# Graph attention layer with pair scores, softmax, aggregation and residual output

A Trainium2 kernel in raw Bass, and a series of changes to it. Each change is traced through the code, then its result is given.

The kernel takes tokens in supertiles of four 128-row tiles and runs one instruction program per engine. The Tensor engine multiplies operands split into fp16 high and low parts into eight PSUM banks: the pair products, the scores, the GCN tiles, the aggregation and the output projection. The Scalar engine takes high parts and exponentials. The Vector engine takes low parts, row terms, masks, softmax steps and residual additions, while the Pool engine and the DMA queues prepare and move operands. A hand-unrolled second round precedes loops over the remaining supertiles, and explicit semaphores, counted per tile, chunk or supertile, order every buffer and bank that two engines share.

## The inputs

The reference program's inputs, by name, type and shape:

~~~text
x: float32 [128, 64, 384]
adj: int32 [128, 64, 64]
L0_gnn_dep_emb_table: float32 [45, 64]
L0_gnn_W1_w: float32 [448, 384]
L0_gnn_W1_b: float32 [384]
L0_gnn_W2_w: float32 [448, 384]
L0_gnn_W2_b: float32 [384]
L0_gnn_gcn_w: float32 [384, 384]
L0_gnn_gcn_b: float32 [384]
L0_gnn_Wo_w: float32 [384, 384]
L0_gnn_Wo_b: float32 [384]
~~~

## The kernel

This version passes the check below. Parts that the changes do not touch are left out, as marked.

~~~python
import concourse.bass as bass
from concourse import mybir
from contextlib import ExitStack
def gnn_layer_program(nc, x, adj, emb, W1, b1, W2, b2, gcn_w, gcn_b, Wo, bo, out):
    f32, f16, i32 = mybir.dt.float32, mybir.dt.float16, mybir.dt.int32
    ALU, ACT, AX = mybir.AluOpType, mybir.ActivationFunctionType, mybir.AxisListType
    P = 128
    GRAPHS, S, D = x.shape
    NT, DE = emb.shape
    DC = D // P
    KT = 4
    GT = P // S
    N = KT * P
    HALF = GRAPHS // GT // 2
    NSUP = GRAPHS * S // N
    EDGE = 1
    EPS = 1e-5
    HIDDEN = 2.0 ** 100
    H_SCALE = 2.0 ** 10
    W_TOP = 2.0 ** 13
    PROJ = 2.0 ** -18
    A_SCALE = 2.0 ** 14
    Z_DOWN = 2.0 ** -14
    Y_SCALE = H_SCALE * PROJ
    S_SCALE = Y_SCALE * H_SCALE
    TINY = 2.0 ** -40
    EXP_MASK = 0x7F800000
    EXP_FLIP = 254 << 23
    COEF_STEPS = 20
    ROOT_SEED = float(0x5f3759df)
    TYPED = range(EDGE + 1, NT)
# ... lines 32 to 35 left out
    with ctx:
        def sb(name, shape, dt=f32):
            return ctx.enter_context(nc.sbuf_tensor(name, shape, dt))
        def sem(name):
            return ctx.enter_context(nc.semaphore(name))
# ... lines 41 to 82 left out
        def wider(slot):
            return x_all[:, slot, :, :].rearrange("p k d -> p (k d)")[:, 0:DC * (D + 1)]\
                   .rearrange("p (c e) -> p c e", c=DC)
# ... lines 86 to 128 left out
        QUARTER = HALF * S // 2
# ... lines 130 to 138 left out
        ty_types = ty_misc[:, DC * P + 2 * KT * S:DC * P + 3 * KT * S].bitcast(i32)\
                   .rearrange("p (k j) -> p k j", k=KT)
        ty_emb = sb("ty_emb", [NT, DE])
        ty_embT = sb("ty_embT", [DE + 1, NT])
        ty_pT = sb("ty_pT", [P, DC, NT])
        ty_qT = sb("ty_qT", [P, DC, NT])
        ty_pqT = sb("ty_pqT", [P, DC, NT])
        ty_vec = x_all[:, NSUP - 9, 0, 0:2 * DC * NT].rearrange("p (v c n) -> p v c n", v=2, c=DC)
        ty_pq = sb("ty_pq", [P, NT])
        ty_value = sb("ty_value", [P, NT])
        ty_row = x_all[:, NSUP - 9, 1, 0:KT * NT].rearrange("p (k n) -> p k n", k=KT)
        ty_stats6 = sb("ty_stats6", [P, KT, 6])
        ty_ln_mul = sb("ty_ln_mul", [P, KT])[:, :]
        ty_ln_add = sb("ty_ln_add", [P, KT])[:, :]
        bank = [ctx.enter_context(nc.psum_tensor(f"bank{i}", [P, 512], f32)) for i in range(8)]
        G_BANK, Z_BANK, HG_BANK, O_BANK = (0, 1, 2), (3, 4, 5), (0, 1, 2, 0), (3, 4, 5, 2)
        LAST_Z_BANK = (0, 1, 6)
        EARLY_BANK = ((3, 4, 5), (1, 2, 3))
        FIRST_HG_BANK = (3, 4, 5, 7)
        WARM_UP = 10
        EARLY_WIDE = 2
        SPREAD, BOUND = 64, 2 * DC
        HALF_TILES = 2
        NORM_ROWS, NORM_WIDE = slice(0, 2 * P), slice(2 * P, 2 * P + 2)
        score_bank = bank[6][:, :].rearrange("p (k g j) -> p k g j", k=KT, g=GT)
        attT_bank = bank[7][:, :].bitcast(f16)[:, 0:N].rearrange("p (k g i) -> p k g i", k=KT, g=GT)
        scores = bank[7][:, N // 2:N].rearrange("p (k j) -> p k j", k=KT)
        early_bank = [[bank[b][:, :].rearrange("p (k t) -> p k t", k=KT) for b in banks] for banks in EARLY_BANK]
        g_bank = [bank[b][:, :].rearrange("p (q i) -> p q i", i=S) for b in G_BANK]
        pq_bank, pair_bank = (bank[b][:, :].rearrange("p (n w) -> p n w", w=SPREAD) for b in (6, 7))
        names = """score_copied summed masked hg_moved attT_copied attT_cleared ident16_made weighted
            att_high att_spread_made att_cleared attT_landed w1_loaded w2_loaded dep_loaded gcn_loaded wo_loaded bo_loaded adj_loaded
            adj_rest_loaded gcn_b_loaded x_loaded ident_zeroed e_one e_loaded ident_made ones_made
# ... lines 172 to 195 left out
        LAST = NSUP - 1
        SC_M, SC_WO, SC_GCN = 0, 1, 2
        WO_NORM, GCN_NORM = 0, 1
        MOVES = 16 * 2 * GT
        def hg_banks(s):
            return FIRST_HG_BANK if isinstance(s, int) and s == 0 else HG_BANK
        def normal_terms(s):
            return (third_mul, third_add) if isinstance(s, int) and s == 2 else (ln_mul, ln_add)
        def typed(eng):
            eng.wait_ge(types_known, 1)
            return eng.If(eng.value_load(has_types[0:1, 0:1], min_val=0, max_val=1))
        @block.sync
        def _(sp):
            def load_x(s):
                sp.dma_start(x_all[:, s, :, :], x_rows[s, :, :, :]).then_inc(x1_loaded if s == 1 else x_loaded, 16)
            def store_out(s):
                sp.wait_ge(o_added, KT * (s + 1))
                sp.dma_start(out_rows[s, :, :, :], x_all[:, s, :, :]).then_inc(stored, 16)
# ... lines 214 to 218 left out
            def transpose_attention(s):
                sp.wait_ge(att_ready, s + 1)
                sp.wait_ge(att_spread_made, GT * s)
                sp.wait_ge(att_cleared, 1)
                sp.wait_ge(z_done, DC * s)
                sp.dma_start_transpose(attT_all[:, :, :, :, :].rearrange("p k b g i -> p (k b) (g i)"),
                                       att_all[:, :, :, :, :].rearrange("p k b g i -> p (k b g i)"))\
                  .then_inc(attT_landed, 16)
            def move_hg(s):
                sp.wait_ge(hg_split, KT * (s + 1))
                if not isinstance(s, int) or s >= 1:
                    sp.wait_ge(z_done, DC * s)
                for g in range(GT):
                    rows = slice(g * S, (g + 1) * S)
                    sp.dma_start(hg_parts[0:S, :, g, :], hg_lo[rows, :, :]).then_inc(hg_moved, 16)
                    sp.dma_start(hg_parts[S:2 * S, :, g, :], hg_hi[rows, :, :]).then_inc(hg_moved, 16)
            def move_last_hg():
                def move_part(lanes, part, tiles):
                    for g in range(GT):
                        sp.dma_start(hg_parts[lanes, tiles, g, :], part[g * S:(g + 1) * S, tiles, :])                          .then_inc(hg_moved, 16)
                sp.wait_ge(z_done, DC * LAST)
                sp.wait_ge(hg_split, KT * LAST + 2)
                move_part(slice(0, S), hg_lo, slice(0, 2))
# ... lines 242 to 257 left out
            with typed(sp):
                sp.dma_start(ty_emb[:, :], emb).then_inc(ty_emb_loaded, 16)
                with sp.Fori(0, NSUP) as s:
                    sp.wait_ge(ty_free, s + 1)
                    sp.dma_start(ty_x, x_rows[s, :, :, :]).then_inc(ty_loaded, 16)
                    sp.dma_start(ty_types, adj_rows[:, bass.ds(KT * s, KT), :]).then_inc(ty_loaded, 16)
                sp.wait_ge(ty_free, NSUP + 1)
            move_hg(0)
            for s in range(LAST):
# ... lines 267 to 282 left out
        def _(pool):
# ... lines 284 to 291 left out
            def coefficients(s, stats, mul, add, counted):
                mean_e, mean_o, m2_e, m2_o = (stats[:, :, n] for n in (1, 4, 2, 5))
                base = COEF_STEPS * s
                def step(dst, in0, in1, op):
                    nc.gpsimd.tensor_tensor(dst, in0, in1, op).then_inc(counted, 1)
# ... lines 297 to 312 left out
                for n in range(2):
                    at = base + 10 + 4 * n
                    pool.wait_ge(counted, at if n else at - 1)
                    step(root_sq, root, root, ALU.mult)
                    pool.wait_ge(counted, at + 1)
# ... lines 318 to 359 left out
            with typed(pool):
                pool.wait_ge(coef_ready, COEF_STEPS * 3)
                with pool.Fori(0, NSUP) as s:
                    pool.wait_ge(ty_stats_ready, s + 1)
                    coefficients(s, ty_stats6, ty_ln_mul, ty_ln_add, ty_coef_ready)
                pool.wait_ge(ty_free, NSUP + 1)
            def token_low(s, tiles=range(KT)):
                pool.wait_ge(h_ready, 2 * KT * s + 2 * (tiles[-1] + 1))
# ... lines 368 to 371 left out
            def iteration(s, nxt=True, nxt2=True):
                if nxt:
                    token_low(s + 1)
                add_bias(s - 1)
                if nxt2:
                    main_coefficients(s + 2)
            def third_high_part(k):
                pool.wait_ge(third_token, k + 1)
                nc.gpsimd.tensor_copy(h_parts[:, k, 0, :], h_tok[:, k, :]).then_inc(h_ready, 2)
# ... lines 381 to 391 left out
        def _(act):
# ... lines 393 to 401 left out
            def normalise(s, tiles=range(KT)):
                if tiles[0] == 0:
                    act.wait_ge(coef_ready, COEF_STEPS * (s + 1))
                    act.wait_ge(h_split, s - 2)
                    act.wait_ge(hT_landed, 16 * (s - 2))
                for k in tiles:
                    for to in (h_tok[:, k, :], h_parts[:, k, 0, :]):
                        nc.scalar.activation(to, x_all[:, s, k, :], ACT.Relu, bias=ln_add[:, k:k + 1],
                                             scale=ln_mul[:, k:k + 1]).then_inc(h_ready, 1)
            def third_tokens(tiles):
                if tiles[0] == 0:
                    act.wait_ge(coef_ready, COEF_STEPS * 3)
                    act.wait_ge(early_t, 2 * DC)
                for k in tiles:
                    nc.scalar.activation(h_tok[:, k, :], x_all[:, 2, k, :], ACT.Relu, bias=third_add[:, k:k + 1],
                                         scale=third_mul[:, k:k + 1]).then_inc(third_token, 1)
# ... lines 418 to 424 left out
            def early_high_part(s, c):
                act.wait_ge(early_t, DC * s + c + 1)
                nc.scalar.activation(hT_parts[s][:, :, 0, c, :], early_bank[s][c], ACT.Relu).then_inc(early_high, 1)
            def gcn_high_part(c):
                act.wait_ge(weight_scales_ready, 1)
                nc.scalar.activation(gw_hi[:, c, 0:D], gcn_raw[:, c, 0:D], ACT.Copy,
                                     scale=scale[:, SC_GCN:SC_GCN + 1]).then_inc(gw_high, 1)
            def types_above(n):
                act.wait_ge(adj_loaded if n < 2 else adj_rest_loaded, 16)
                piece = adj_all.rearrange("p t j -> p (t j)")[:, n * QUARTER:(n + 1) * QUARTER]
                nc.scalar.activation(type_scratch[n], piece, ACT.Relu, bias=const_all[:, 0, 0:1], scale=0.5 / EDGE,
                                     accum_out=type_sum[:, n:n + 1]).then_inc(type_sums, 1)
            def wo_high_part(c):
                act.wait_ge(wo_scale_ready, 1)
                nc.scalar.activation(wo_hi[:, c, :], wo_raw[:, c, :], ACT.Copy,
                                     scale=scale[:, SC_WO:SC_WO + 1]).then_inc(wo_high, 1)
# ... lines 441 to 450 left out
            def m_high_part(d):
                act.wait_ge(m_done, d + 1)
                act.wait_ge(m_scale_ready, 1)
                nc.scalar.activation(m_hi[:, d, :], bank[d][:, 0:D], ACT.Copy,
                                     scale=scale[:, SC_M:SC_M + 1]).then_inc(m_high, 1)
            def g_high_part(s, c):
                act.wait_ge(g_done, DC * s + c + 1)
                if c == 0 and (not isinstance(s, int) or s >= 1):
                    act.wait_ge(s_done, s)
                nc.scalar.activation(g_parts[:, c, :, 0, :], g_bank[c], ACT.Identity,
                                     bias=pair_bias[:, c:c + 1], scale=PROJ).then_inc(g_high, 1)
            def g_whole(c):
                nc.scalar.activation(g_bank[c], g_bank[c], ACT.Identity,
                                     bias=pair_bias[:, c:c + 1], scale=PROJ).then_inc(g_copied, 1)
            def z_parts(s, c, z_bank):
                act.wait_ge(z_done, DC * s + c + 1)
                if c == 0 and (not isinstance(s, int) or s >= 1):
                    act.wait_ge(o_done, KT * s)
                nc.scalar.activation(z_hi[:, c, :], z_bank, ACT.Relu,
                                     bias=gcn_bias[:, c:c + 1], scale=Z_DOWN).then_inc(z_high, 1)
                nc.scalar.activation(z_bank, z_bank, ACT.Relu,
                                     bias=gcn_bias[:, c:c + 1], scale=Z_DOWN).then_inc(z_copied, 1)
            def hg_high_part(s, k):
                act.wait_ge(hg_done, KT * s + k + 1)
                nc.scalar.activation(hg_hi[:, k, :], bank[hg_banks(s)[k]][:, 0:D], ACT.Copy,
                                     scale=PROJ).then_inc(hg_high, 1)
            for c in range(DC):
                act.wait_ge(w_transposed, c + 1)
                nc.scalar.activation(w1T[:, c, :], bank[c][:, 0:D], ACT.Copy).then_inc(w_copied, 1)
            gcn_norm()
            wo_norm()
            m_high_part(0)
            early_normalise(0, range(EARLY_WIDE, KT))
            m_high_part(1)
            early_high_part(0, 0)
            m_high_part(2)
# ... lines 487 to 509 left out
            with typed(act):
                with act.Fori(0, NSUP) as s:
# ... lines 512 to 515 left out
                    ins.then_inc(ty_h_ready, 1)
                act.wait_ge(ty_free, NSUP + 1)
            def attention_out(n):
                act.wait_ge(attT_done, n)
                if n == 2:
                    act.wait_ge(z_done, DC * LAST)
                nc.scalar.activation(attT_parts[:, :, :, :], attT_bank[:, :, :, :],
                                     ACT.Copy).then_inc(attT_copied, 1)
            def move_scores(s, pairs=range(GT)):
                if pairs[0] == 0:
                    act.wait_ge(s_done, s + 1)
                for g in pairs:
                    if g:
                        act.wait_ge(summed, GT * s + g)
                    to, at = slice(g * S, (g + 1) * S), slice((1 - g) * S, (2 - g) * S)
                    nc.scalar.activation(score_moved[to, :, :], score_bank[at, :, g, :],
                                         ACT.Copy).then_inc(score_copied, 1)
            def exponentials(s):
                act.wait_ge(exp_bias_ready, s + 1)
                for k in range(KT):
                    nc.scalar.activation(scores[:, k, :], scores[:, k, :], ACT.Exp,
                                         bias=exp_bias[:, k:k + 1], scale=exp_scale[:, 0:1],
                                         accum_out=row_sum[:, k:k + 1]).then_inc(exp_done, 1)
            def aggregated(s):
                last = isinstance(s, int) and s == LAST
                for c in range(DC):
                    z_parts(s - 1, c, bank[Z_BANK[c]][:, :])
                    if c == 0:
                        act.wait_ge(z_done, DC * s)
                    if c == 2 and last:
                        act.wait_ge(row_ready, KT * s + DC)
                    hg_high_part(s, c)
                if not last:
                    hg_high_part(s, DC)
            def second_round():
                wo_high_part(0)
                for c in range(DC):
                    early_high_part(1, c)
                move_scores(0, range(1))
                wo_high_part(1)
                wo_high_part(2)
                g_high_part(1, 0)
                move_scores(0, range(1, GT))
                g_whole(0)
                g_high_part(1, 1)
                g_whole(1)
                exponentials(0)
                g_high_part(1, 2)
                g_whole(2)
                third_tokens(range(0, HALF_TILES))
                attention_out(1)
                third_tokens(range(HALF_TILES, KT))
                z_parts(0, 0, bank[Z_BANK[0]][:, :])
                act.wait_ge(z_done, DC)
                hg_high_part(1, 0)
                z_parts(0, 1, bank[Z_BANK[1]][:, :])
                z_parts(0, 2, bank[Z_BANK[2]][:, :])
                for k in range(1, KT):
                    hg_high_part(1, k)
                move_scores(1)
                exponentials(1)
                normalise(3)
            def iteration(s, nxt2=True):
                for c in range(DC):
                    g_high_part(s, c)
                    g_whole(c)
                aggregated(s)
                move_scores(s)
                if isinstance(s, int) and s == LAST:
                    act.wait_ge(row_ready, KT * NSUP)
                    hg_high_part(s, DC)
                if nxt2:
                    normalise(s + 2, range(0, 2))
                exponentials(s)
                if nxt2:
                    normalise(s + 2, range(2, KT))
# ... lines 592 to 600 left out
        def _(dve):
            def statistics(s):
                early = isinstance(s, int) and s < 2
                dve.wait_ge(x1_loaded if early and s == 1 else x_loaded, 16 if early else 16 * s)
                third = isinstance(s, int) and s == 2
                if not isinstance(s, int) or s > 3:
# ... lines 607 to 610 left out
            def part_statistics(s, tiles):
                if s == 0:
                    dve.wait_ge(x_loaded, 16)
                elif s == 1:
                    dve.wait_ge(x1_loaded, 16)
                    dve.wait_ge(coef_ready, COEF_STEPS)
                else:
                    dve.wait_ge(x_loaded, 16 * s)
                    dve.wait_ge(coef_ready, COEF_STEPS * 2)
                for k in tiles:
                    ins = nc.vector.bn_stats(stats6[:, k, :], x_all[:, s, k, :])
                if tiles[-1] == KT - 1:
                    ins.then_inc(stats_ready, 1)
            def early_low_part(s, c):
                dve.wait_ge(early_high, DC * s + c + 1)
                nc.vector.scalar_tensor_tensor(hT_parts[s][:, :, 1, c, :], early_bank[s][c], 0.0, hT_parts[s][:, :, 0, c, :],
                                               ALU.max, ALU.subtract).then_inc(early_low, 1)
            def gcn_low_part(c):
                dve.wait_ge(gw_high, c + 1)
                low_part(gw_lo[:, c, 0:D], gcn_raw[:, c, 0:D], gw_hi[:, c, 0:D], SC_GCN).then_inc(gw_split, 1)
            def first_coefficients():
# ... lines 632 to 655 left out
                def square(n):
                    dve.wait_ge(coef_step, 6 + 3 * n)
                    nc.vector.scalar_tensor_tensor(sq, root, -0.5, root, ALU.mult, ALU.mult).then_inc(coef_step, 1)
                def times_var(n):
                    dve.wait_ge(coef_step, 7 + 3 * n)
                    nc.vector.tensor_tensor(sq, sq, var, ALU.mult).then_inc(coef_step, 1)
                def refine(n):
                    dve.wait_ge(coef_step, 8 + 3 * n)
                    nc.vector.scalar_tensor_tensor(root, sq, 1.5, root, ALU.add, ALU.mult).then_inc(coef_step, 1)
# ... lines 665 to 678 left out
                dve.wait_ge(coef_step, 15)
                nc.vector.tensor_scalar(ln_mul, root, H_SCALE * D ** 0.5, None, ALU.mult).then_inc(coef_step, 1)
                scale_ready(SC_M, SC_M + 1, 1, m_scale_ready)
                dve.wait_ge(coef_step, 16)
# ... lines 683 to 686 left out
            def peak_exponent(lo, hi, base):
                dve.wait_ge(scale_step, base)
                nc.vector.tensor_scalar(peak_bits[:, lo:hi], peak[:, lo:hi].bitcast(i32), EXP_MASK, None,
                                        ALU.bitwise_and).then_inc(scale_step, 1)
# ... lines 691 to 696 left out
            def scale_ready(lo, hi, base, counted):
                dve.wait_ge(scale_step, base + 3)
                nc.vector.tensor_scalar(scale[:, lo:hi], flip_bits[:, lo:hi].bitcast(f32), W_TOP, None,
                                        ALU.mult).then_inc(counted, 1)
            def low_part(low, raw, high, col):
                return nc.vector.scalar_tensor_tensor(low, raw, scale[:, col:col + 1], high,
                                                      ALU.mult, ALU.subtract)
            def hg_low_part(s, k):
                dve.wait_ge(hg_high, KT * s + k + 1)
                if not isinstance(s, int) or s >= 1:
                    dve.wait_ge(hg_moved, MOVES * s)
                nc.vector.scalar_tensor_tensor(hg_lo[:, k, :], bank[hg_banks(s)[k]][:, 0:D], PROJ,
                                               hg_hi[:, k, :], ALU.mult, ALU.subtract).then_inc(hg_split, 1)
# ... lines 710 to 731 left out
            def m_low_part(d):
                dve.wait_ge(m_high, d + 1)
                low_part(m_lo[:, d, :], bank[d][:, 0:D], m_hi[:, d, :], SC_M).then_inc(m_split, 1)
# ... lines 735 to 778 left out
            def g_low_part(s, c):
                dve.wait_ge(g_copied, DC * s + c + 1)
                nc.vector.tensor_tensor(g_parts[:, c, :, 1, :], g_bank[c], g_parts[:, c, :, 0, :],
                                        ALU.subtract).then_inc(g_split, 1)
            def rows_and_low(s, k):
                dve.wait_ge(hg_high, KT * s + k + 1)
                row_of(s, k)
                hg_low_part(s, k)
            def row_of(s, k):
                nc.vector.tensor_scalar(row_term[:, k:k + 1], bank[hg_banks(s)[k]][:, D:D + 1], Y_SCALE,
                                        pq_scaled[:, 0:1], ALU.mult, ALU.add).then_inc(row_ready, 1)
            def wo_low_part(c):
                dve.wait_ge(wo_high, c + 1)
                low_part(wo_lo[:, c, :], wo_raw[:, c, :], wo_hi[:, c, :], SC_WO).then_inc(wo_split, 1)
            g_low_part(0, 0)
            g_low_part(0, 1)
# ... lines 795 to 797 left out
            dve.wait_ge(type_step, 1)
            nc.vector.tensor_scalar(has_types[0:1, :], type_top[0:1, 0:1], 0.0, None, ALU.is_gt).then_inc(types_known, 1)
            g_low_part(0, 2)
            early_normalise(1, range(EARLY_WIDE, KT))
# ... lines 802 to 804 left out
            with typed(dve):
# ... lines 806 to 830 left out
                nc.vector.tensor_scalar(ty_vec[:, :, :, :], ty_vec[:, :, :, :], Y_SCALE, None,
                                        ALU.mult).then_inc(ty_dve_step, 1)
                nc.vector.tensor_scalar(ty_pq[:, :], ty_pq[:, :], S_SCALE, None, ALU.mult).then_inc(ty_dve_step, 1)
                dve.wait_ge(ty_dve_step, 2 * DC + 7)
                dve.wait_ge(bias_made, 2)
                nc.vector.sem_inc(ty_free, 1)
                with dve.Fori(0, NSUP) as s:
# ... lines 838 to 840 left out
                    dve.wait_ge(ty_base_made, 2 * s + 1)
                    nc.vector.tensor_scalar(here, here, HIDDEN, None, ALU.mult).then_inc(ty_base_made, 1)
                    for k in range(KT):
                        ins = nc.vector.bn_stats(ty_stats6[:, k, :], ty_x[:, k, :])
# ... lines 845 to 875 left out
            def attention_high(n):
                dve.wait_ge(attT_copied, n)
                if n == 1:
                    dve.wait_ge(attT_cleared, 1)
                else:
                    dve.wait_ge(z_done, DC * LAST)
                for g in range(GT):
                    nc.vector.tensor_copy(attT_hi[g * S:(g + 1) * S, :, g, :],
                                          attT_bank[0:S, :, g, :]).then_inc(attT_high, 1)
            def z_low_part(s, c, z_bank):
                dve.wait_ge(z_copied, DC * s + c + 1)
                nc.vector.tensor_tensor(z_lo[:, c, :], z_bank, z_hi[:, c, :],
                                        ALU.subtract).then_inc(z_split, 1)
            def add_output(s, tiles):
                dve.wait_ge(x_biased, s + 1)
                for k in tiles:
                    dve.wait_ge(o_done, KT * s + k + 1)
                    nc.vector.scalar_tensor_tensor(x_all[:, s, k, :], bank[O_BANK[k]][:, 0:D],
                                                   out_scale[:, 0:1], x_all[:, s, k, :],
                                                   ALU.mult, ALU.add).then_inc(o_added, 1)
            def all_masks(s):
                dve.wait_ge(row_ready, KT * (s + 1))
                for k in range(KT):
                    nc.vector.tensor_scalar(masks[:, k, :], bias_all[:, KT * s + k, :], row_term[:, k:k + 1],
                                            None, ALU.add).then_inc(masked, 1)
            def last_masks():
                dve.wait_ge(row_ready, KT * LAST + DC)
                for k in range(DC):
                    nc.vector.tensor_scalar(masks[:, k, :], bias_all[:, KT * LAST + k, :], row_term[:, k:k + 1],
                                            None, ALU.add).then_inc(masked, 1)
                nc.vector.tensor_copy(masks[:, DC, :], bias_all[:, KT * LAST + DC, :]).then_inc(masked, 1)
            def last_row():
                dve.wait_ge(hg_done, KT * NSUP)
                row_of(LAST, DC)
                dve.wait_ge(row_ready, KT * NSUP)
                dve.wait_ge(scored, LAST + 1)
                nc.vector.tensor_scalar(scores[:, DC, :], scores[:, DC, :], row_term[:, DC:DC + 1], None,
                                        ALU.add).then_inc(scored, 1)
            def masked_scores(s, last=False):
                if not last:
                    all_masks(s)
                dve.wait_ge(s_done, s + 1)
                dve.wait_ge(masked, KT * (s + 1))
                for g in range(GT):
                    if g:
                        dve.wait_ge(score_copied, GT * s + g)
                    rows = slice(g * S, (g + 1) * S)
                    nc.vector.tensor_tensor(scores[rows, :, :], score_bank[rows, :, g, :], masks[rows, :, :],
                                            ALU.add).then_inc(summed, 1)
                dve.wait_ge(summed, GT * (s + 1))
                dve.wait_ge(score_copied, GT * (s + 1))
                nc.vector.tensor_tensor(scores[:, :, :], scores[:, :, :], score_moved[:, :, :],
                                        ALU.add).then_inc(scored, 1)
                if last:
                    last_row()
                dve.wait_ge(scored, s + 2 if last else s + 1)
                nc.vector.tensor_reduce(row_max[:, :], scores[:, :, :], AX.X, ALU.max).then_inc(maxed, 1)
                dve.wait_ge(maxed, s + 1)
                nc.vector.tensor_scalar(exp_bias[:, :], row_max[:, :], exp_nscale[:, 0:1], None,
                                        ALU.mult).then_inc(exp_bias_ready, 1)
            def attention(s):
                dve.wait_ge(exp_done, KT * (s + 1))
                nc.vector.reciprocal(row_inv[:, :], row_sum[:, :]).then_inc(inverted, 1)
                dve.wait_ge(inverted, s + 1)
                nc.vector.tensor_tensor(scores[:, :, :], scores[:, :, :],
                                        row_inv[:, :].unsqueeze(2).broadcast_to([P, KT, S]),
                                        ALU.mult).then_inc(weighted, 1)
                dve.wait_ge(weighted, s + 1)
                if isinstance(s, int) and s == 1:
                    dve.wait_ge(attT_done, 1)
                    dve.wait_ge(att_cleared, 1)
                elif not isinstance(s, int) or s > 1:
                    dve.wait_ge(attT_landed, 16 * (s - 1))
                nc.vector.tensor_scalar(att_parts[:, :, 0, :], scores[:, :, :], A_SCALE, None,
                                        ALU.mult).then_inc(att_high, 1)
                if not isinstance(s, int) or 1 <= s < LAST:
                    for g in range(GT):
                        rows = slice(g * S, (g + 1) * S)
                        nc.vector.tensor_scalar(att_spread[rows, :, g, :], scores[rows, :, :], A_SCALE, None,
                                                ALU.mult).then_inc(att_spread_made, 1)
                dve.wait_ge(att_high, s + 1)
                nc.vector.scalar_tensor_tensor(att_parts[:, :, 1, :], scores[:, :, :], A_SCALE,
                                               att_parts[:, :, 0, :], ALU.mult, ALU.subtract)\
                  .then_inc(att_ready, 1)
            def second_round():
                for c in range(DC):
                    early_low_part(1, c)
                dve.wait_ge(bias_made, 1)
                masked_scores(0)
                g_low_part(1, 0)
                g_low_part(1, 1)
                wo_low_part(0)
                attention(0)
                g_low_part(1, 2)
                wo_low_part(1)
                attention_high(1)
                part_statistics(3, range(KT))
                z_low_part(0, 0, bank[Z_BANK[0]][:, :])
                rows_and_low(1, 0)
                z_low_part(0, 1, bank[Z_BANK[1]][:, :])
                wo_low_part(2)
                z_low_part(0, 2, bank[Z_BANK[2]][:, :])
                for k in range(1, KT):
                    rows_and_low(1, k)
                dve.wait_ge(bias_made, 2)
                scored_and_added(1)
            def aggregated(s):
                for c in range(DC):
                    if c == 2 and isinstance(s, int) and s == LAST:
                        last_aggregated()
                        return
                    z_low_part(s - 1, c, bank[Z_BANK[c]][:, :])
                    rows_and_low(s, c)
                rows_and_low(s, DC)
                scored_and_added(s)
            def scored_and_added(s):
                masked_scores(s)
                add_output(s - 1, range(2))
                attention(s)
                add_output(s - 1, range(2, KT))
            def last_aggregated():
                dve.wait_ge(hg_done, KT * LAST + DC)
                row_of(LAST, 2)
                last_masks()
# ... lines 1000 to 1006 left out
            def iteration(s, nxt2=True):
                g_low_part(s, 0)
                g_low_part(s, 1)
                g_low_part(s, 2)
                if nxt2:
                    statistics(s + 2)
                aggregated(s)
# ... lines 1014 to 1024 left out
        def _(pe):
            def split_product(dst, left, right, before=None):
                last = None
                for c in range(DC):
                    if before:
                        before(c)
                    (lh, ll), (rh, rl) = left(c), right(c)
                    nc.tensor.matmul(dst, lh, rh, start=(c == 0), stop=False)
                    nc.tensor.matmul(dst, lh, rl, start=False, stop=False)
                    last = nc.tensor.matmul(dst, ll, rh, start=False, stop=(c == DC - 1))
                return last
            def hg_read(tiles):
                pe.wait_ge(hg_split, tiles)
            def keep_warm(count, b):
                for _ in range(count):
                    nc.tensor.matmul(bank[b][:, 0:P], ones[:, :], ones[:, :], start=True, stop=True)
# ... lines 1041 to 1061 left out
            def spread(column):
                return column.broadcast_to([column.shape[0], SPREAD])
            def m_step(d, c, columns):
                return nc.tensor.matmul(bank[d][:, 0:columns], w1T[:, c, d * P:(d + 1) * P], w2T[:, c, 0:columns],
                                        start=(c == 0), stop=(c == DC - 1))
# ... lines 1067 to 1112 left out
            def scores_of(s, half):
# ... lines 1114 to 1127 left out
                last.then_inc(s_done, 1)
            def g_chunk(c, half, before=None):
                split_product(bank[G_BANK[c]][:, :],
                              lambda d: (m_hi[:, d, c * P:(c + 1) * P], m_lo[:, d, c * P:(c + 1) * P]),
                              lambda d: (hT_parts[half][:, :, 0, d, :], hT_parts[half][:, :, 1, d, :]), before).then_inc(g_done, 1)
            def chunk_ready(s):
                def wait(d):
# ... lines 1135 to 1141 left out
            def gcn_ready(d):
                pe.wait_ge(gw_split, d + 1)
                if d == 0:
                    pe.wait_ge(gw_vector, 1)
            def hg_tile(s, k, half, before=None):
                split_product(bank[hg_banks(s)[k]][:, 0:D + 1],
                              lambda d: (hT_parts[half][:, k, 0, d, :], hT_parts[half][:, k, 1, d, :]),
                              lambda d: (gw_hi[:, d, :], gw_lo[:, d, :]), before).then_inc(hg_done, 1)
            for c in range(DC):
                g_chunk(c, 0, chunk_ready(0) if c == 0 else None)
# ... lines 1152 to 1158 left out
            with typed(pe):
# ... lines 1160 to 1180 left out
                with pe.Fori(0, NSUP) as s:
# ... lines 1182 to 1193 left out
                    with pe.Fori(TYPED.start, TYPED.stop) as t:
                        pe.wait_ge(ty_staged, len(TYPED) * s + t - TYPED.start + 1)
                        for c in range(DC):
                            last = nc.tensor.matmul(bank[4][:, :], ty_stage[:, c, :], ty_hT[:, c, :],
                                                    start=(c == 0), stop=(c == DC - 1))
                        last.then_inc(ty_column_done, 1)
                pe.wait_ge(ty_free, NSUP + 1)
            early_transposes(1)
            pe.wait_ge(g_split, DC)
            scores_of(0, 0)
            def transposed_attention(s):
                pe.wait_ge(att_ready, s)
                if s == 1:
                    pe.wait_ge(ident16_made, 1)
                else:
                    pe.wait_ge(attT_high, GT)
                    pe.wait_ge(attT_copied, 1)
                for k in range(KT):
                    last = nc.tensor.transpose(attT_bank[:, k, :, :], att_parts[:, k, :, :], ident16[:, :])
                last.then_inc(attT_done, 1)
            def free_hg_tile(s, k, half):
                if k < DC:
                    pe.wait_ge(g_split, DC * s + k + 1)
                else:
                    hg_read(KT * s + 1)
                hg_tile(s, k, half)
            def aggregation(s, z_bank):
                if isinstance(s, int) and s == 1:
                    pe.wait_ge(attT_high, GT)
                    pe.wait_ge(attT_copied, 1)
                else:
                    pe.wait_ge(attT_landed, 16 * (s - 1))
                hg_read(KT * s)
                pe.wait_ge(hg_moved, MOVES * s)
                for c in range(DC):
                    if not isinstance(s, int) or 2 <= s <= LAST:
                        pe.wait_ge(o_added, KT * (s - 2) + c + 1)
                    for k in range(KT):
                        cols = slice(c * P, (c + 1) * P)
                        nc.tensor.matmul(bank[z_bank[c]][:, k * P:(k + 1) * P], hg_hi[:, k, cols],
                                         attT_hi[:, k, :, :], start=True, stop=False)
                        for g in range(GT):
                            at = k * P + g * S
                            last = nc.tensor.matmul(bank[z_bank[c]][:, at:at + S], hg_parts[:, k, g, cols],
                                                    attT_parts[:, k, g, :], start=False, stop=(g == GT - 1))
                    last.then_inc(z_done, 1)
            def last_aggregation():
                pe.wait_ge(attT_copied, 2)
                hg_read(KT * NSUP)
                pe.wait_ge(score_copied, GT * NSUP)
                pe.wait_ge(summed, GT * NSUP)
                pe.wait_ge(hg_moved, MOVES * LAST + 16 * 3 * GT)
                for c in range(DC):
                    for k in range(KT):
                        for g in range(GT):
                            at = k * P + g * S
                            nc.tensor.matmul(bank[LAST_Z_BANK[c]][:, at:at + S], hg_parts[:, k, g, c * P:(c + 1) * P],
                                             attT_parts[:, k, g, :], start=(k == 0 and g == 0), stop=False,
                                             skip_group_check=True)
                    pe.wait_ge(attT_high, GT * 2)
                    for k in range(KT):
                        last = nc.tensor.matmul(bank[LAST_Z_BANK[c]][:, k * P:(k + 1) * P],
                                                hg_hi[:, k, c * P:(c + 1) * P], attT_hi[:, k, :, :], start=False,
                                                stop=True, skip_group_check=True)
                    last.then_inc(z_done, 1)
            def output(s):
                pe.wait_ge(z_split, DC * s)
                for k in range(KT):
                    rows = slice(k * P, (k + 1) * P)
                    if k == DC and isinstance(s, int) and s == LAST:
                        transposed_attention(LAST + 1)
                    if k == DC:
                        hg_read(KT * s + DC)
                    split_product(bank[O_BANK[k]][:, 0:D],
                                  lambda e: (z_hi[:, e, rows], z_lo[:, e, rows]),
                                  lambda e: (wo_hi[:, e, :], wo_lo[:, e, :])).then_inc(o_done, 1)
            def scored_supertile(s, half):
                pe.wait_ge(g_split, DC * (s + 1))
                pe.wait_ge(score_copied, GT * s)
                pe.wait_ge(summed, GT * s)
                scores_of(s, half)
            def second_round():
                for c in range(DC):
                    g_chunk(c, 1, chunk_ready(1) if c == 0 else None)
                free_hg_tile(1, 0, 1)
                free_hg_tile(1, 1, 1)
                transposed_attention(1)
                free_hg_tile(1, 2, 1)
                aggregation(1, Z_BANK)
                scored_supertile(1, 1)
                free_hg_tile(1, 3, 1)
                pe.wait_ge(wo_split, DC)
                output(1)
            def iteration(s, half):
                for c in range(DC):
                    if c == 0:
                        hg_read(KT * s)
                    if c == DC - 1:
                        pe.wait_ge(o_added, KT * (s - 1))
                    g_chunk(c, half, chunk_ready(s) if c == 0 else None)
                last = isinstance(s, int) and s == LAST
                for k in range(KT):
                    if last and k == DC:
                        scored_supertile(s, half)
                    free_hg_tile(s, k, half)
                    if k == 0:
                        aggregation(s, Z_BANK)
                if not last:
                    scored_supertile(s, half)
                output(s)
            def last_output():
                for e in range(DC):
                    pe.wait_ge(z_high, DC * LAST + e + 1)
                    for k in range(KT):
# ... lines 1308 to 1312 left out
                        nc.tensor.matmul(bank[O_BANK[k]][:, 0:D], z_rows, wo_lo[:, e, :], start=False, stop=False)
                pe.wait_ge(z_split, DC * (LAST + 1))
                for k in range(KT):
                    for e in range(DC):
                        last = nc.tensor.matmul(bank[O_BANK[k]][:, 0:D], z_lo[:, e, k * P:(k + 1) * P],
                                                wo_hi[:, e, :], start=False, stop=(e == DC - 1))
                    last.then_inc(o_done, 1)
            second_round()
            with pe.Fori(1, LAST // 2) as pair:
# ... lines 1322 to 1327 left out
_INS = ['x', 'adj', 'L0_gnn_dep_emb_table', 'L0_gnn_W1_w', 'L0_gnn_W1_b', 'L0_gnn_W2_w', 'L0_gnn_W2_b',
        'L0_gnn_gcn_w', 'L0_gnn_gcn_b', 'L0_gnn_Wo_w', 'L0_gnn_Wo_b']
def kernel(**inputs):
# ... lines 1331 to 1336 left out
    for name in _INS:
        a = _np.ascontiguousarray(inputs[name])
        arrays[f"in_{name}_dram"] = a
        args.append(nc.dram_tensor(f"in_{name}_dram", a.shape, _mybir.dt.from_np(a.dtype), kind="ExternalInput").ap())
    shape = inputs['x'].shape
    args.append(nc.dram_tensor("out_0_dram", shape, _mybir.dt.float32, kind="ExternalOutput").ap())
# ... lines 1343 to 1346 left out
~~~

## The check

Each version is built for the chip and then run in the instruction-level simulator with its race detector on. The run must end, and the outputs must be finite and agree with the reference within bounds. A version can fail by a data race (a PSUM bank conflict among them), a semaphore race, a deadlock, NaN or inf, wrong values, a read of memory that it has not written, or a refusal by the build. The simulator fills memory that was never written with NaN and refuses most reads of bytes that still belong to an earlier tile.

## Change 1, to the kernel above

~~~diff
--- before.py
+++ after.py
@@ -565,14 +565,12 @@
                 third_tokens(range(0, HALF_TILES))
                 attention_out(1)
                 third_tokens(range(HALF_TILES, KT))
-                z_parts(0, 0, bank[Z_BANK[0]][:, :])
-                act.wait_ge(z_done, DC)
-                hg_high_part(1, 0)
-                z_parts(0, 1, bank[Z_BANK[1]][:, :])
-                z_parts(0, 2, bank[Z_BANK[2]][:, :])
-                for k in range(1, KT):
+                for c in range(DC):
+                    z_parts(0, c, bank[Z_BANK[c]][:, :])
+                move_scores(1, range(1))
+                for k in range(KT):
                     hg_high_part(1, k)
-                move_scores(1)
+                move_scores(1, range(1, GT))
                 exponentials(1)
                 normalise(3)
             def iteration(s, nxt2=True):
~~~

The change reorders the Scalar engine's `second_round`, running all three `z_parts` first, then the first half of `move_scores(1)`, then the four `hg_high_part` calls and the second half. Two things are to be checked: whether `s_done` can reach 2 before any `hg_high_part(1, k)` has run, and whether `aggregation(1, Z_BANK)` has finished reading `hg_hi` before `hg_high_part(1, 0)` overwrites it.

The second `s_done` comes from `scored_supertile(1, 1)`, which waits for `g_split` at 6, `score_copied` at 2 and `summed` at 2. The Scalar and Vector work behind those counts is issued ahead of the reordered lines. On the Tensor queue the first wait for a new high part is in `free_hg_tile(1, 3, 1)`, through `hg_read(KT * s + 1)` for `hg_split` at 5, and it stands after `scored_supertile(1, 1)`. So `s_done` reaches 2 and `move_scores(1, range(1))` runs.

The four high parts then feed `rows_and_low(1, k)`, `row_ready` reaches 8, and `masked_scores(1)` raises `summed` to 3 for the remaining move. Its second sum needs `score_copied` at 3, which the first move already gave.

`aggregation(1, Z_BANK)` reads `hg_hi` in three chunks and raises `z_done` on each chunk's last matmul. The deleted wait asked for 3. The third `z_parts` call asks for `DC * s + c + 1`, also 3, and stands ahead of `hg_high_part(1, 0)`. The Trainium skill's page "TensorE: Matmul & The Clock Gate" states that matmuls complete in program order, and `aggregation` itself waited for `hg_moved` at `MOVES * s`, which covers the DMA reads, so every read of `hg_hi` is over.

Verdict: it passes the check.

Result: the version passed the check.

## Change 2, to the kernel above

~~~diff
--- before.py
+++ after.py
@@ -1256,8 +1256,12 @@
                                                 hg_hi[:, k, c * P:(c + 1) * P], attT_hi[:, k, :, :], start=False,
                                                 stop=True, skip_group_check=True)
                     last.then_inc(z_done, 1)
+            def z_ready(c):
+                pe.wait_ge(z_split, c + 1)
             def output(s):
-                pe.wait_ge(z_split, DC * s)
+                first = isinstance(s, int) and s == 1
+                if not first:
+                    pe.wait_ge(z_split, DC * s)
                 for k in range(KT):
                     rows = slice(k * P, (k + 1) * P)
                     if k == DC and isinstance(s, int) and s == LAST:
@@ -1266,7 +1270,8 @@
                         hg_read(KT * s + DC)
                     split_product(bank[O_BANK[k]][:, 0:D],
                                   lambda e: (z_hi[:, e, rows], z_lo[:, e, rows]),
-                                  lambda e: (wo_hi[:, e, :], wo_lo[:, e, :])).then_inc(o_done, 1)
+                                  lambda e: (wo_hi[:, e, :], wo_lo[:, e, :]),
+                                  z_ready if first and k == 0 else None).then_inc(o_done, 1)
             def scored_supertile(s, half):
                 pe.wait_ge(g_split, DC * (s + 1))
                 pe.wait_ge(score_copied, GT * s)
~~~

The change replaces the single `z_split` wait of `output(1)` with one wait per chunk, made by `z_ready` inside the first tile's `split_product`. Two things are to be checked: whether `z_split` at 1 means that bank 3 is no longer needed when the first product overwrites it, and whether every `z_hi` and `z_lo` chunk read by any tile is covered by a wait.

`z_split` reaches 1 with `z_low_part(0, 0, bank[Z_BANK[0]][:, :])`, which reads bank 3. That instruction waited for `z_copied` at 1, raised by the Scalar engine's in-place write of bank 3, itself behind the activation that filled `z_hi` chunk 0. Chunks 1 and 2 live in banks 4 and 5. Output tile 0 goes to `O_BANK[0]`, bank 3, and `split_product` calls `before(c)` ahead of its matmuls. The product with `start=True` therefore meets a bank whose three accesses are over.

Within tile 0, `z_ready` waits for 1, 2 and 3 before chunks 0, 1 and 2. Count `e + 1` covers `z_lo` chunk `e` directly and `z_hi` chunk `e` through `z_copied`. Tiles 1 to 3 pass `None`, yet their matmuls follow the wait for 3 in the Tensor engine's program, so banks 4 and 5 are also free when overwritten.

Tile 3 uses bank 2 and keeps `hg_read(KT * s + DC)`, a wait for 7. None of the low parts that these waits count depends on `output(1)`, so every count arrives. Every other `s` still waits for `DC * s`.

Verdict: it passes the check.

Result: the version passed the check.

## Change 3, on top of change 1

~~~diff
--- before.py
+++ after.py
@@ -151,7 +151,7 @@
         ty_ln_mul = sb("ty_ln_mul", [P, KT])[:, :]
         ty_ln_add = sb("ty_ln_add", [P, KT])[:, :]
         bank = [ctx.enter_context(nc.psum_tensor(f"bank{i}", [P, 512], f32)) for i in range(8)]
-        G_BANK, Z_BANK, HG_BANK, O_BANK = (0, 1, 2), (3, 4, 5), (0, 1, 2, 0), (3, 4, 5, 2)
+        G_BANK, Z_BANK, HG_BANK, O_BANK = (0, 1, 2), (3, 4, 5), (0, 1, 2, 7), (3, 4, 5, 2)
         LAST_Z_BANK = (0, 1, 6)
         EARLY_BANK = ((3, 4, 5), (1, 2, 3))
         FIRST_HG_BANK = (3, 4, 5, 7)
@@ -548,12 +548,11 @@
                 if not last:
                     hg_high_part(s, DC)
             def second_round():
-                wo_high_part(0)
                 for c in range(DC):
                     early_high_part(1, c)
                 move_scores(0, range(1))
-                wo_high_part(1)
-                wo_high_part(2)
+                for c in range(DC):
+                    wo_high_part(c)
                 g_high_part(1, 0)
                 move_scores(0, range(1, GT))
                 g_whole(0)
@@ -569,6 +568,7 @@
                     z_parts(0, c, bank[Z_BANK[c]][:, :])
                 move_scores(1, range(1))
                 for k in range(KT):
+                    act.wait_ge(row_ready, KT + k + 1)
                     hg_high_part(1, k)
                 move_scores(1, range(1, GT))
                 exponentials(1)
@@ -912,6 +912,9 @@
             def masked_scores(s, last=False):
                 if not last:
                     all_masks(s)
+                summed_scores(s)
+                score_maxima(s, last)
+            def summed_scores(s):
                 dve.wait_ge(s_done, s + 1)
                 dve.wait_ge(masked, KT * (s + 1))
                 for g in range(GT):
@@ -920,6 +923,7 @@
                     rows = slice(g * S, (g + 1) * S)
                     nc.vector.tensor_tensor(scores[rows, :, :], score_bank[rows, :, g, :], masks[rows, :, :],
                                             ALU.add).then_inc(summed, 1)
+            def score_maxima(s, last=False):
                 dve.wait_ge(summed, GT * (s + 1))
                 dve.wait_ge(score_copied, GT * (s + 1))
                 nc.vector.tensor_tensor(scores[:, :, :], scores[:, :, :], score_moved[:, :, :],
@@ -967,16 +971,24 @@
                 g_low_part(1, 2)
                 wo_low_part(1)
                 attention_high(1)
+                wo_low_part(2)
                 part_statistics(3, range(KT))
-                z_low_part(0, 0, bank[Z_BANK[0]][:, :])
-                rows_and_low(1, 0)
-                z_low_part(0, 1, bank[Z_BANK[1]][:, :])
-                wo_low_part(2)
-                z_low_part(0, 2, bank[Z_BANK[2]][:, :])
-                for k in range(1, KT):
-                    rows_and_low(1, k)
+                for c in range(DC):
+                    z_low_part(0, c, bank[Z_BANK[c]][:, :])
+                    dve.wait_ge(hg_done, KT + c + 1)
+                    row_of(1, c)
+                dve.wait_ge(hg_done, KT * 2)
+                row_of(1, DC)
                 dve.wait_ge(bias_made, 2)
-                scored_and_added(1)
+                all_masks(1)
+                summed_scores(1)
+                for k in range(DC):
+                    hg_low_part(1, k)
+                score_maxima(1)
+                hg_low_part(1, DC)
+                add_output(0, range(2))
+                attention(1)
+                add_output(0, range(2, KT))
             def aggregated(s):
                 for c in range(DC):
                     if c == 2 and isinstance(s, int) and s == LAST:
@@ -1204,6 +1216,7 @@
                 if s == 1:
                     pe.wait_ge(ident16_made, 1)
                 else:
+                    hg_read(KT * NSUP)
                     pe.wait_ge(attT_high, GT)
                     pe.wait_ge(attT_copied, 1)
                 for k in range(KT):
@@ -1213,7 +1226,9 @@
                 if k < DC:
                     pe.wait_ge(g_split, DC * s + k + 1)
                 else:
-                    hg_read(KT * s + 1)
+                    hg_read(KT * s)
+                    pe.wait_ge(attT_high, GT)
+                    pe.wait_ge(attT_copied, 1)
                 hg_tile(s, k, half)
             def aggregation(s, z_bank):
                 if isinstance(s, int) and s == 1:
@@ -1254,8 +1269,12 @@
                                                 hg_hi[:, k, c * P:(c + 1) * P], attT_hi[:, k, :, :], start=False,
                                                 stop=True, skip_group_check=True)
                     last.then_inc(z_done, 1)
+            def z_ready(c):
+                pe.wait_ge(z_split, c + 1)
             def output(s):
-                pe.wait_ge(z_split, DC * s)
+                first = isinstance(s, int) and s == 1
+                if not first:
+                    pe.wait_ge(z_split, DC * s)
                 for k in range(KT):
                     rows = slice(k * P, (k + 1) * P)
                     if k == DC and isinstance(s, int) and s == LAST:
@@ -1264,7 +1283,8 @@
                         hg_read(KT * s + DC)
                     split_product(bank[O_BANK[k]][:, 0:D],
                                   lambda e: (z_hi[:, e, rows], z_lo[:, e, rows]),
-                                  lambda e: (wo_hi[:, e, :], wo_lo[:, e, :])).then_inc(o_done, 1)
+                                  lambda e: (wo_hi[:, e, :], wo_lo[:, e, :]),
+                                  z_ready if first and k == 0 else None).then_inc(o_done, 1)
             def scored_supertile(s, half):
                 pe.wait_ge(g_split, DC * (s + 1))
                 pe.wait_ge(score_copied, GT * s)
~~~

The change moves the fourth `HG_BANK` tile to bank 7, takes the second round's rows and score sums before its low parts, and waits per chunk in `output(1)`. Two things are to be checked: whether the `hg_tile` columns in bank 7 are never live together with `scores` or `attT_bank`, and whether every `row_ready` wait before `hg_high_part(1, k)` can be met.

`hg_tile(1, 3, 1)` now fills columns 0 to 384 of bank 7. `attT_bank` holds columns 0 to 255 and is emptied first, since `free_hg_tile` waits for `attT_high` at 2 and `attT_copied` at 1. `scores` holds columns 256 to 511. On the Vector queue `row_of(1, DC)` raises `row_ready` to 8, then `summed_scores(1)` waits for `s_done` at 2 and `masked` at 8 and writes `scores` on partitions 0 to 63. On the Scalar queue `hg_high_part(1, 3)` waits for `row_ready` at 8 and reads columns 0 to 383.

Neither Vector wait counts `hg_high`, so the write and the read are unordered. The Trainium skill's page "PSUM — Partial Sum Buffer" makes this a collision, and columns 256 to 383 overlap besides. A second fault, `hg_low_part(1, DC)` reading the overwritten columns, stands behind `score_maxima(1)` and is met later.

The `row_ready` waits themselves can be met. `row_of(1, k)` needs `hg_done` at 5 to 8, and the tiles need no new high part. `z_copied` is raised ahead of those waits. The data race in bank 7 decides.

Verdict: it fails with a data race.

Result: the version failed with a data race.

~~~text
PsumBankConflict: PSUM bank conflict (core 0): DVE WRITE(bank7) and the earlier Activation READ(bank7) both use PSUM bank 7, partitions 0-31, and nothing orders them: the earlier instruction is Activation instruction #74 and engine DVE is only synchronized with Activation instructions through #69. Two engines may not access one 2048-byte PSUM bank within the same 32-partition quadrant at the same time, reads included and whether or not their bytes overlap (here partitions 0-127 on Activation and 0-63 on DVE): the bank is one single-ported RAM per partition and the hardware does not arbitrate. On trn2 the NEFF runs to completion and NRT reports TRAINIUM_NC_ERROR_TYPE_PSUM_COLLISION (NRT_EXEC_COMPLETED_WITH_ERR, code 1004), a colliding read can return corrupted data and a colliding Activation or DVE write is mostly dropped; measured for every pairing of a PE write, an Activation read or write and a DVE read or write in one block, clean across quadrants and across banks. Order the two with a semaphore wait, or put them on different banks. (neuron-cc's scheduler fences such pairs, in a pass concourse does not run; Tile serializes the accesses to each PSUM bank.)
[cut]
~~~

## Change 4, on top of change 1

~~~diff
--- before.py
+++ after.py
@@ -151,7 +151,7 @@
         ty_ln_mul = sb("ty_ln_mul", [P, KT])[:, :]
         ty_ln_add = sb("ty_ln_add", [P, KT])[:, :]
         bank = [ctx.enter_context(nc.psum_tensor(f"bank{i}", [P, 512], f32)) for i in range(8)]
-        G_BANK, Z_BANK, HG_BANK, O_BANK = (0, 1, 2), (3, 4, 5), (0, 1, 2, 0), (3, 4, 5, 2)
+        G_BANK, Z_BANK, HG_BANK, O_BANK = (0, 1, 2), (3, 4, 5), (0, 1, 2, 7), (3, 4, 5, 2)
         LAST_Z_BANK = (0, 1, 6)
         EARLY_BANK = ((3, 4, 5), (1, 2, 3))
         FIRST_HG_BANK = (3, 4, 5, 7)
@@ -548,12 +548,11 @@
                 if not last:
                     hg_high_part(s, DC)
             def second_round():
-                wo_high_part(0)
                 for c in range(DC):
                     early_high_part(1, c)
                 move_scores(0, range(1))
-                wo_high_part(1)
-                wo_high_part(2)
+                for c in range(DC):
+                    wo_high_part(c)
                 g_high_part(1, 0)
                 move_scores(0, range(1, GT))
                 g_whole(0)
@@ -912,6 +911,9 @@
             def masked_scores(s, last=False):
                 if not last:
                     all_masks(s)
+                summed_scores(s)
+                score_maxima(s, last)
+            def summed_scores(s):
                 dve.wait_ge(s_done, s + 1)
                 dve.wait_ge(masked, KT * (s + 1))
                 for g in range(GT):
@@ -920,6 +922,7 @@
                     rows = slice(g * S, (g + 1) * S)
                     nc.vector.tensor_tensor(scores[rows, :, :], score_bank[rows, :, g, :], masks[rows, :, :],
                                             ALU.add).then_inc(summed, 1)
+            def score_maxima(s, last=False):
                 dve.wait_ge(summed, GT * (s + 1))
                 dve.wait_ge(score_copied, GT * (s + 1))
                 nc.vector.tensor_tensor(scores[:, :, :], scores[:, :, :], score_moved[:, :, :],
@@ -967,16 +970,24 @@
                 g_low_part(1, 2)
                 wo_low_part(1)
                 attention_high(1)
+                wo_low_part(2)
                 part_statistics(3, range(KT))
-                z_low_part(0, 0, bank[Z_BANK[0]][:, :])
-                rows_and_low(1, 0)
-                z_low_part(0, 1, bank[Z_BANK[1]][:, :])
-                wo_low_part(2)
-                z_low_part(0, 2, bank[Z_BANK[2]][:, :])
-                for k in range(1, KT):
-                    rows_and_low(1, k)
+                for c in range(DC):
+                    z_low_part(0, c, bank[Z_BANK[c]][:, :])
+                    dve.wait_ge(hg_done, KT + c + 1)
+                    row_of(1, c)
+                dve.wait_ge(hg_done, KT * 2)
+                row_of(1, DC)
                 dve.wait_ge(bias_made, 2)
-                scored_and_added(1)
+                all_masks(1)
+                summed_scores(1)
+                for k in range(DC):
+                    hg_low_part(1, k)
+                score_maxima(1)
+                hg_low_part(1, DC)
+                add_output(0, range(2))
+                attention(1)
+                add_output(0, range(2, KT))
             def aggregated(s):
                 for c in range(DC):
                     if c == 2 and isinstance(s, int) and s == LAST:
@@ -1204,6 +1215,7 @@
                 if s == 1:
                     pe.wait_ge(ident16_made, 1)
                 else:
+                    hg_read(KT * NSUP)
                     pe.wait_ge(attT_high, GT)
                     pe.wait_ge(attT_copied, 1)
                 for k in range(KT):
@@ -1213,7 +1225,9 @@
                 if k < DC:
                     pe.wait_ge(g_split, DC * s + k + 1)
                 else:
-                    hg_read(KT * s + 1)
+                    hg_read(KT * s)
+                    pe.wait_ge(attT_high, GT)
+                    pe.wait_ge(attT_copied, 1)
                 hg_tile(s, k, half)
             def aggregation(s, z_bank):
                 if isinstance(s, int) and s == 1:
@@ -1254,8 +1268,12 @@
                                                 hg_hi[:, k, c * P:(c + 1) * P], attT_hi[:, k, :, :], start=False,
                                                 stop=True, skip_group_check=True)
                     last.then_inc(z_done, 1)
+            def z_ready(c):
+                pe.wait_ge(z_split, c + 1)
             def output(s):
-                pe.wait_ge(z_split, DC * s)
+                first = isinstance(s, int) and s == 1
+                if not first:
+                    pe.wait_ge(z_split, DC * s)
                 for k in range(KT):
                     rows = slice(k * P, (k + 1) * P)
                     if k == DC and isinstance(s, int) and s == LAST:
@@ -1264,7 +1282,8 @@
                         hg_read(KT * s + DC)
                     split_product(bank[O_BANK[k]][:, 0:D],
                                   lambda e: (z_hi[:, e, rows], z_lo[:, e, rows]),
-                                  lambda e: (wo_hi[:, e, :], wo_lo[:, e, :])).then_inc(o_done, 1)
+                                  lambda e: (wo_hi[:, e, :], wo_lo[:, e, :]),
+                                  z_ready if first and k == 0 else None).then_inc(o_done, 1)
             def scored_supertile(s, half):
                 pe.wait_ge(g_split, DC * (s + 1))
                 pe.wait_ge(score_copied, GT * s)
~~~

The change moves the fourth `HG_BANK` tile to bank 7, issues `row_of` after `hg_done` alone, sums scores before the low parts, and waits per chunk in `output(1)`. Two things are to be checked: whether `row_of(1, k)` and `hg_high_part(1, k)` are kept from accessing one bank together, and whether `scores` in bank 7 never overwrites `hg_tile` columns still to be read.

`row_of(1, 0)` reads column 384 of bank 0 behind `dve.wait_ge(hg_done, KT + c + 1)`, a wait for 5. `hg_high_part(1, 0)` reads columns 0 to 383 of bank 0 behind its own `hg_done` wait for 5. In the version it starts from, `rows_and_low` waited for `hg_high` ahead of the row. That wait is gone, and the Scalar engine's `second_round` waits for no `row_ready`. The `s_done` count it passes covers `g_split` and `summed`, both raised by Vector instructions ahead of the row.

So one count releases both reads, on the same bank and all 128 partitions, with nothing ordering them. The Trainium skill's page "PSUM — Partial Sum Buffer" counts a Scalar read against a Vector read as a collision, disjoint columns included.

In bank 7, tile 3 holds columns 0 to 384 and `scores` columns 256 to 511. `summed_scores(1)` waits for `s_done`, `masked` and `score_copied` but for no high part, and `hg_low_part(1, DC)` runs after `score_maxima(1)`, so columns are overwritten before they are read. That second fault stands behind all four rows on the Vector queue; bank 0 is met first.

Verdict: it fails with a data race.

Result: the version failed with a data race.

~~~text
PsumBankConflict: PSUM bank conflict (core 0): Activation READ(bank0) and the earlier DVE READ(bank0) both use PSUM bank 0, partitions 0-31, and nothing orders them: the earlier instruction is DVE instruction #119 and engine Activation is only synchronized with DVE instructions through #112. Two engines may not access one 2048-byte PSUM bank within the same 32-partition quadrant at the same time, reads included and whether or not their bytes overlap (here partitions 0-127 on DVE and 0-127 on Activation): the bank is one single-ported RAM per partition and the hardware does not arbitrate. On trn2 the NEFF runs to completion and NRT reports TRAINIUM_NC_ERROR_TYPE_PSUM_COLLISION (NRT_EXEC_COMPLETED_WITH_ERR, code 1004), a colliding read can return corrupted data and a colliding Activation or DVE write is mostly dropped; measured for every pairing of a PE write, an Activation read or write and a DVE read or write in one block, clean across quadrants and across banks. Order the two with a semaphore wait, or put them on different banks. (neuron-cc's scheduler fences such pairs, in a pass concourse does not run; Tile serializes the accesses to each PSUM bank.)
[cut]
~~~

## Change 5, on top of change 1

~~~diff
--- before.py
+++ after.py
@@ -463,11 +463,15 @@
                 nc.scalar.activation(g_bank[c], g_bank[c], ACT.Identity,
                                      bias=pair_bias[:, c:c + 1], scale=PROJ).then_inc(g_copied, 1)
             def z_parts(s, c, z_bank):
+                z_high_part(s, c, z_bank)
+                z_whole(c, z_bank)
+            def z_high_part(s, c, z_bank):
                 act.wait_ge(z_done, DC * s + c + 1)
                 if c == 0 and (not isinstance(s, int) or s >= 1):
                     act.wait_ge(o_done, KT * s)
                 nc.scalar.activation(z_hi[:, c, :], z_bank, ACT.Relu,
                                      bias=gcn_bias[:, c:c + 1], scale=Z_DOWN).then_inc(z_high, 1)
+            def z_whole(c, z_bank):
                 nc.scalar.activation(z_bank, z_bank, ACT.Relu,
                                      bias=gcn_bias[:, c:c + 1], scale=Z_DOWN).then_inc(z_copied, 1)
             def hg_high_part(s, k):
@@ -548,12 +552,11 @@
                 if not last:
                     hg_high_part(s, DC)
             def second_round():
-                wo_high_part(0)
                 for c in range(DC):
                     early_high_part(1, c)
                 move_scores(0, range(1))
-                wo_high_part(1)
-                wo_high_part(2)
+                for c in range(DC):
+                    wo_high_part(c)
                 g_high_part(1, 0)
                 move_scores(0, range(1, GT))
                 g_whole(0)
@@ -565,10 +568,15 @@
                 third_tokens(range(0, HALF_TILES))
                 attention_out(1)
                 third_tokens(range(HALF_TILES, KT))
-                for c in range(DC):
+                z_high_part(0, 0, bank[Z_BANK[0]][:, :])
+                act.wait_ge(z_done, DC)
+                hg_high_part(1, 0)
+                z_whole(0, bank[Z_BANK[0]][:, :])
+                for c in range(1, DC):
                     z_parts(0, c, bank[Z_BANK[c]][:, :])
                 move_scores(1, range(1))
-                for k in range(KT):
+                for k in range(1, KT):
+                    act.wait_ge(row_ready, KT + k + 1)
                     hg_high_part(1, k)
                 move_scores(1, range(1, GT))
                 exponentials(1)
@@ -912,6 +920,9 @@
             def masked_scores(s, last=False):
                 if not last:
                     all_masks(s)
+                summed_scores(s)
+                score_maxima(s, last)
+            def summed_scores(s):
                 dve.wait_ge(s_done, s + 1)
                 dve.wait_ge(masked, KT * (s + 1))
                 for g in range(GT):
@@ -920,6 +931,7 @@
                     rows = slice(g * S, (g + 1) * S)
                     nc.vector.tensor_tensor(scores[rows, :, :], score_bank[rows, :, g, :], masks[rows, :, :],
                                             ALU.add).then_inc(summed, 1)
+            def score_maxima(s, last=False):
                 dve.wait_ge(summed, GT * (s + 1))
                 dve.wait_ge(score_copied, GT * (s + 1))
                 nc.vector.tensor_tensor(scores[:, :, :], scores[:, :, :], score_moved[:, :, :],
@@ -967,16 +979,23 @@
                 g_low_part(1, 2)
                 wo_low_part(1)
                 attention_high(1)
+                wo_low_part(2)
                 part_statistics(3, range(KT))
-                z_low_part(0, 0, bank[Z_BANK[0]][:, :])
                 rows_and_low(1, 0)
-                z_low_part(0, 1, bank[Z_BANK[1]][:, :])
-                wo_low_part(2)
-                z_low_part(0, 2, bank[Z_BANK[2]][:, :])
-                for k in range(1, KT):
-                    rows_and_low(1, k)
+                for c in range(DC):
+                    z_low_part(0, c, bank[Z_BANK[c]][:, :])
+                    dve.wait_ge(hg_done, KT + c + 2)
+                    row_of(1, c + 1)
                 dve.wait_ge(bias_made, 2)
-                scored_and_added(1)
+                all_masks(1)
+                summed_scores(1)
+                for k in range(1, DC):
+                    hg_low_part(1, k)
+                score_maxima(1)
+                hg_low_part(1, DC)
+                add_output(0, range(2))
+                attention(1)
+                add_output(0, range(2, KT))
             def aggregated(s):
                 for c in range(DC):
                     if c == 2 and isinstance(s, int) and s == LAST:
~~~

The change splits `z_parts` and `masked_scores` in two, runs `hg_high_part(1, 0)` before `z_whole(0)`, and takes the second round's remaining rows and score sums before their low parts. Two things are to be checked: whether the waits on `row_ready`, `hg_done` and `hg_high` between the engines form no cycle, and whether bank 0 is fully read before `free_hg_tile(1, 3, 1)` overwrites it.

On the Scalar queue `hg_high_part(1, 0)` needs `z_done` at 3 and `hg_done` at 5, both from Tensor work that waits for no `hg_high_part(1, k)`. It raises `hg_high` to 5, and `rows_and_low(1, 0)` raises `row_ready` and `hg_split` to 5. `z_whole(0)` and two `z_parts` calls then bring `z_copied` to 3, and `hg_split` at 5 lets `free_hg_tile(1, 3, 1)` bring `hg_done` to 8.

The Vector engine needs only `z_copied` at 1 to 3 and `hg_done` at 6 to 8 for rows 1 to 3, so `row_ready` reaches 8. That releases the Scalar waits for 6, 7 and 8, each of which also keeps `hg_high_part(1, k)` off its bank until `row_of(1, k)` has read it. The Vector waits for `hg_high` at 6 and above come after `summed_scores(1)`, which needs `score_copied` at 3 from the move ahead of the Scalar waits. The last move needs `summed` at 3, which `summed_scores(1)` raises before any of those Vector waits. There is no cycle.

Bank 0 has three readers of tile 0: `hg_high_part(1, 0)`, `row_of(1, 0)` and `hg_low_part(1, 0)`. The last waits for `hg_high` at 5, follows the row on the strictly in-order Vector queue and raises `hg_split` to 5, exactly what `hg_read(KT * s + 1)` awaits before the overwrite.

Verdict: it passes the check.

Result: the version passed the check.
